# Pipelined layer stack: state-space scan, chunked attention, mixture-of-experts FFN

A Trainium2 kernel in raw Bass, and a series of changes to it. Each change is traced through the code, then its result is given.

`run_block` emits one program per engine; all but the sync engine's walk the FFN chunks in steps (in the setup block ACT and DVE walk weight splits instead), and `interleave` slips the side stages `Finish`, `Ssm`, `Pre`, `Att` and `Head` between the steps by slot number, lowest first and list order on ties. The FFN takes its gate and mix products from three `pg` banks that `gate_bank` hands out in a ring, its up products from two `pu` banks, and sums the down products in `pd`. The side stages share the two `side_ps` banks: `take` waits for `bank_free` of the use two before, `fill` raises `bank_full`, and the reading engine raises `bank_free`. With the form "tanh", ACT writes tanh(g/2) into `h_b`, DVE turns it into (h + 1)·g and raises `gated`, and DVE then multiplies it by the up product. Inside a block semaphore counts alone order the engines, and every block ends by clearing them between two barriers.

## The inputs

The reference program's inputs, by name, type and shape:

~~~text
L0_attn_a_x: float32 [8, 512, 128]
L0_attn_a_W_in: float32 [128, 128]
L0_attn_a_Kx: float32 [64, 1, 3]
L0_attn_a_Kz: float32 [64, 1, 3]
L0_attn_a_W_xproj: float32 [24, 64]
L0_attn_a_W_dt: float32 [64, 8]
L0_attn_a_b_dt: float32 [64]
L0_attn_a_A_log: float32 [64, 8]
L0_attn_a_D: float32 [64]
L0_attn_a_W_out: float32 [128, 128]
L0_attn_b_Wq: float32 [128, 128]
L0_attn_b_bq: float32 [128]
L0_attn_b_Wk: float32 [128, 128]
L0_attn_b_bk: float32 [128]
L0_attn_b_Wv: float32 [128, 128]
L0_attn_b_bv: float32 [128]
L0_attn_b_Wo: float32 [128, 128]
L0_attn_b_bo: float32 [128]
L0_ffn_w_router: float32 [128, 8]
L0_ffn_w_gating: float32 [128, 8]
L0_ffn_w_gate: float32 [8, 128, 512]
L0_ffn_w_up: float32 [8, 128, 512]
L0_ffn_w_down: float32 [8, 512, 128]
~~~

## The kernel

This version passes the check below. Parts that the changes do not touch are left out, as marked.

~~~python
import contextlib
import numpy as np
import concourse.bass as bass
from concourse import mybir
from concourse.alu_op_type import AluOpType as ALU
F32 = mybir.dt.float32
F32R = mybir.dt.float32r
ACT = mybir.ActivationFunctionType
AX = mybir.AxisListType.X
B, L, D = 8, 512, 128
P = 128
TT = L // P
INNER, DSTATE, DTRANK = 64, 8, 8
KT = INNER * DSTATE // P
HEADS, HD = 16, 8
CHUNK, LEFT = 10, 25
QT = 100
NQT = -(-L // QT)
KW = QT + LEFT + 1
E, F = 8, 512
NCH = E * F // P
CPE = F // P
LAG = 4
HH_SSM, HH_ATT = (0, 1, 2, 3), (0, 1, 2, 3)
FORM_SSM, FORM_ATT = "tanh", "tanh"
PACE = 2
EPS = 1e-5
NEG = -1e30
_COLS = {}
DBG = {}
def _layout():
    at = 0
    for name, n in (("w_bc", 16), ("w_dtx", 128), ("w_dt", 128), ("w_q", 128), ("w_k", 128), ("w_v", 128),
                    ("w_in", 128), ("k_conv", 3),
                    ("b_dt", 1), ("a_log", KT), ("d_skip", 1), ("w_out_y", 128), ("w_out_z", 128),
                    ("w_route", 2 * E), ("b_q", 4), ("b_k", 4),
                    ("b_v", 128), ("w_o", 128), ("b_o", 128), ("ident", 128),
                    ("mask", KW), ("sel", E), ("lo_ssm", 1), ("lo_q", 1),
                    ("lo_k", 1)):
        _COLS[name] = (at, n)
        at += n
    return at
NPACK = _layout()
NRAW = _COLS["w_in"][0]
def build(nc, x_d, pack_d, wg_d, wu_d, wd_d, out_d):
    ctx = contextlib.ExitStack()
    with ctx:
        def sb(name, shape, dt=F32):
            return ctx.enter_context(nc.sbuf_tensor(name, shape, dt))
        def sem(name):
            s = ctx.enter_context(nc.semaphore(name))
            sems.append(s)
            return s
        sems = []
        pack = sb("pack", [P, NPACK - NRAW])
        def pk(name):
            at, n = _COLS[name]
            return pack[:, at - NRAW:at - NRAW + n] if at >= NRAW else raw[:, at:at + n]
# ... lines 59 to 101 left out
        NU = 8 * KW
# ... lines 103 to 113 left out
        XW = L + 2
# ... lines 115 to 120 left out
        pg = [ctx.enter_context(nc.psum_tensor(f"pg{i}", [P, L], F32)) for i in range(3)]
        pu = [ctx.enter_context(nc.psum_tensor(f"pu{i}", [P, L], F32)) for i in range(2)]
        pd = ctx.enter_context(nc.psum_tensor("pd", [P, L], F32))
        side_ps = [ctx.enter_context(nc.psum_tensor(f"ps{i}", [P, L], F32)) for i in range(2)]
# ... lines 125 to 145 left out
            def __init__(self, eng, s):
                self.eng, self.s, self.n = eng, s, 0
            def count(self, ins):
                self.n += 1
                ins.then_inc(self.s, 1)
            def wait(self):
                self.eng.wait_ge(self.s, self.n)
            def __call__(self, ins):
                self.count(ins)
                self.wait()
        class Banks:
            def __init__(self):
                self.n = {}
                self.sf = {}; self.sr = {}
            def take(self, pe, name):
                u = self.n[name] = len(self.n)
                self.sf[u] = DBG.get("pe")
                if u >= 2:
                    pe.wait_ge(bank_free[u % 2], u // 2)
                return side_ps[u % 2]
            def ps(self, name):
                return side_ps[self.n[name] % 2]
            def fill(self, ins, name):
                ins.then_inc(bank_full[self.n[name] % 2], 1)
            def wait(self, eng, name):
                u = self.n[name]
                eng.wait_ge(bank_full[u % 2], u // 2 + 1)
            def free(self, ins, name):
                self.sr[self.n[name]] = DBG.get("cur")
                ins.then_inc(bank_free[self.n[name] % 2], 1)
            def wait_free(self, eng, name):
                u = self.n[name]
                eng.wait_ge(bank_free[u % 2], u // 2 + 1)
        def split3(out, w, x_parts, first=True, last=True):
            nc.tensor.matmul(out, w[0], x_parts[0], start=first, stop=False)
            nc.tensor.matmul(out, w[0], x_parts[1], start=False, stop=False)
            return nc.tensor.matmul(out, w[1], x_parts[0], start=False, stop=last)
        def pairs(rows_d):
            return rows_d.rearrange("(i r) l d -> i r l d", r=2)
        def rows(x):
            return x[:, :, :].rearrange("p t d -> p (t d)")
# ... lines 187 to 190 left out
        def norm_dve(dve, link, kind, k, x, xn):
# ... lines 192 to 199 left out
            for t in range(TT):
                nc.vector.tensor_scalar(xn[:, t, :], x[:, t, :], mv[:, t, 0:1], rstd[:, t:t + 1],
                                        ALU.subtract, ALU.mult).then_inc(out, 1)
        def norm_pool(pool, link, kind, k):
            stats, rstd_done, _ = ln_sems[kind]
            pool.wait_ge(stats, TT * (k + 1))
            link(nc.gpsimd.tensor_scalar(rstd[:, :], mv[:, :, 1], EPS, None, ALU.add))
            nc.gpsimd.tensor_tensor(rstd[:, :], rstd[:, :], half[:, :], ALU.pow).then_inc(rstd_done, 1)
        def norm_pe(pe, b, kind, k, name, xn):
            ps = b.take(pe, name)
            pe.wait_ge(ln_sems[kind][2], TT * (k + 1))
            for t in range(TT):
                last = nc.tensor.transpose(ps[:, t * P:(t + 1) * P], xn[:, t, :], ident)
            b.fill(last, name)
        class Finish:
            @staticmethod
            def programs():
                return dict(pe=Finish.pe, dve=Finish.dve)
            @staticmethod
            def pe(pe, link, b, ph, k):
                yield ph.o
                name = (ph, "fin")
                ps = b.take(pe, name)
                if not ph.first:
                    pe.wait_ge(ffn_ready, ph.m)
                for t in range(TT):
                    last = nc.tensor.transpose(ps[:, t * P:(t + 1) * P], ffn_out[:, t * P:(t + 1) * P], ident)
                b.fill(last, name)
            @staticmethod
            def dve(dve, link, b, ph, k):
                yield ph.o
                name, (src, dst) = (ph, "fin"), ph.fin
                b.wait(dve, name)
                b.free(nc.vector.tensor_tensor(rows(dst), b.ps(name)[:, :], rows(src), ALU.add), name)
                b.wait_free(dve, name)
        class Head:
            @staticmethod
            def programs():
                return dict(pe=Head.pe, act=Head.act, dve=Head.dve, pool=Head.pool)
            @staticmethod
            def at(ph):
                return ph.t_head
            @staticmethod
# ... lines 243 to 262 left out
            def act(act, link, b, ph, k):
# ... lines 264 to 266 left out
                ps = b.ps((ph, "ln2"))
                nc.scalar.copy(fx[slot][:, :], ps[:, :]).then_inc(fx_f32, 1)
                nc.scalar.copy(fxh[slot][:, :], ps[:, :]).then_inc(fx_hi, 1)
                yield t0 + 5
                b.wait_free(act, (ph, "route"))
# ... lines 272 to 310 left out
            def pool(pool, link, b, ph, k):
                yield ph.t_head
                norm_pool(pool, link, "ffn_ln", k)
        class Ssm:
            @staticmethod
            def programs():
                return dict(pe=Ssm.pe, act=Ssm.act, dve=Ssm.dve, pool=Ssm.pool)
            @staticmethod
            def pe(pe, link, b, ph, k0):
                yield 2
                norm_pe(pe, b, "ssm_ln", k0, (ph, "ln1"), xn_arena)
                yield 4
                ps = b.take(pe, (ph, "win"))
                b.wait_free(pe, (ph, "ln1"))
                b.fill(nc.tensor.matmul(ps[:, :], pk("w_in"), sxT, start=True, stop=True), (ph, "win"))
                yield 8
                pe.wait_ge(xs_done, k0 + 1)
                ps = b.take(pe, (ph, "dt"))
                for v in range(2):
                    last = nc.tensor.matmul(ps[:, :], wdt[v][:, :], xs, start=v == 0, stop=v == 1)
                b.fill(last, (ph, "dt"))
                for k in range(KT):
                    for w, name in ((0, (ph, "b", k)), (DSTATE, (ph, "c", k))):
                        yield 8 + 3 * k + (1.5 if w else 0)
                        ps = b.take(pe, name)
                        for v in range(2):
                            last = nc.tensor.matmul(ps[:, :],
                                                    wbc[v][:, w + 2 * k:w + 2 * k + 2, :].rearrange("p a b -> p (a b)"),
                                                    xs, start=v == 0, stop=v == 1)
                        b.fill(last, name)
                yield 23
                ps = b.take(pe, (ph, "proj"))
                pe.wait_ge(y_done, KT * (k0 + 1))
                for t in range(TT):
                    out = ps[:, t * P:(t + 1) * P]
                    nc.tensor.matmul(out, tot[:, t * P:(t + 1) * P], pk("w_out_y"), start=True, stop=False)
                    last = nc.tensor.matmul(out, zb[0:INNER, t * P:(t + 1) * P], pk("w_out_z")[0:INNER, :],
                                            start=False, stop=True)
                b.fill(last, (ph, "proj"))
            @staticmethod
            def act(act, link, b, ph, k0):
# ... lines 352 to 355 left out
                b.wait_free(act, (ph, "win"))
                nc.scalar.activation(xb2[0:INNER, :], cv[0:INNER, :], ACT.Silu).then_inc(silu_x, 1)
                nc.scalar.activation(xb2[INNER:P, :], cv[0:INNER, :], ACT.Silu).then_inc(silu_x, 1)
                nc.scalar.activation(zb[0:INNER, :], cv[INNER:P, :], ACT.Silu).then_inc(silu_x, 1)
                act.wait_ge(silu_x, 3 * k0 + 2)
                nc.scalar.activation(xsm, xb2, ACT.Copy, scale=pk("lo_ssm")).then_inc(xs_m, 1)
                for k in range(KT):
                    yield 9 + 3 * k
                    if k >= 1:
                        act.wait_ge(scan_done, KT * k0 + k)
                    b.wait(act, (ph, "b", k))
                    b.free(nc.scalar.activation(btile, b.ps((ph, "b", k))[:, :], ACT.Tanh), (ph, "b", k))
                    yield 10 + 3 * k
                    if k >= 2:
                        act.wait_ge(y_done, KT * k0 + k - 1)
                    b.wait(act, (ph, "c", k))
                    b.free(nc.scalar.activation(ctile[:, k % 2, :], b.ps((ph, "c", k))[:, :], ACT.Tanh, scale=-1.0),
                           (ph, "c", k))
                    if k == 0:
                        yield 10
                        b.wait_free(act, (ph, "dt"))
                        link(nc.scalar.activation(delta, delta, ACT.Exp))
                        nc.scalar.activation(delta, delta, ACT.Ln, bias=1.0).then_inc(dt_soft, 1)
                        act.wait_ge(delta_done, k0 + 1)
                    if k in (0, 2):
# ... lines 381 to 387 left out
            def dve(dve, link, b, ph, k0):
                yield 0
                dve.wait_ge(raw_loaded, 16 * (k0 + 1))
                for s in norm_dve(dve, link, "ssm_ln", k0, x_raw, xn_arena):
                    yield s
                yield 5
                b.wait(dve, (ph, "win"))
                ps, kc = b.ps((ph, "win")), pk("k_conv")
                link(nc.vector.tensor_scalar(cv, ps[:, :], kc[:, 1:2], None, ALU.mult))
                link(nc.vector.scalar_tensor_tensor(cv[:, 1:L], ps[:, 0:L - 1], kc[:, 0:1], cv[:, 1:L], ALU.mult, ALU.add))
                b.free(nc.vector.scalar_tensor_tensor(cv[:, 0:L - 1], ps[:, 1:L], kc[:, 2:3], cv[:, 0:L - 1],
                                                      ALU.mult, ALU.add), (ph, "win"))
                yield 7
                dve.wait_ge(xs_m, k0 + 1)
                nc.vector.tensor_tensor(xs, xb2, xsm.bitcast(F32), ALU.subtract).then_inc(xs_done, 1)
                yield 8.5
                b.wait(dve, (ph, "dt"))
                b.free(nc.vector.tensor_scalar(delta, b.ps((ph, "dt"))[:, :], pk("b_dt"), 20.0, ALU.add, ALU.min),
                       (ph, "dt"))
                yield 10
                dve.wait_ge(dt_soft, k0 + 1)
                nc.vector.tensor_scalar(delta, delta, 1e-4, 1.0, ALU.max, ALU.min).then_inc(delta_done, 1)
                for k in range(KT):
                    yield 11 + 3 * k
                    d = dec[:, k % 2, :]
                    dve.wait_ge(dec_exp, KT * k0 + k + 1)
                    link(nc.vector.tensor_scalar(d, d, 1e-4, 1.0, ALU.max, ALU.min))
                    dve.wait_ge(bx_done, KT * k0 + k + 1)
                    link(nc.vector.scalar_tensor_tensor(btile, d, 1.0, btile, ALU.subtract, ALU.mult))
                    nc.vector.tensor_tensor_scan(d, d, btile, 0.0, ALU.mult, ALU.add).then_inc(scan_done, 1)
                    if k == 0:
                        yield 13
                        dve.wait_ge(y_part, k0 + 1)
                        nc.vector.scalar_tensor_tensor(tot, xb2, pk("d_skip"), ctile[:, 0, :], ALU.mult,
                                                       ALU.add).then_inc(y_done, 1)
                yield 23
                b.wait(dve, (ph, "proj"))
# ... lines 425 to 429 left out
            def pool(pool, link, b, ph, k0):
                yield 0
                norm_pool(pool, link, "ssm_ln", k0)
                for k in range(KT):
                    yield 10 + 3 * k
                    b.wait_free(pool, (ph, "b", k))
                    nc.gpsimd.tensor_tensor(btile, btile, xb2, ALU.mult).then_inc(bx_done, 1)
                    yield 12 + 3 * k
                    b.wait_free(pool, (ph, "c", k))
                    pool.wait_ge(scan_done, KT * k0 + k + 1)
                    c = ctile[:, k % 2, :]
                    if k == 0:
                        nc.gpsimd.tensor_tensor(c, c, dec[:, 0, :], ALU.mult).then_inc(y_part, 1)
                    else:
                        link(nc.gpsimd.tensor_tensor(c, c, dec[:, k % 2, :], ALU.mult))
                        pool.wait_ge(y_done, KT * k0 + k)
                        nc.gpsimd.tensor_tensor(tot, tot, c, ALU.add).then_inc(y_done, 1)
        class Pre:
            @staticmethod
            def programs():
                return dict(pe=Pre.pe, act=Pre.act, dve=Pre.dve, pool=Pre.pool)
            @staticmethod
            def pe(pe, link, b, ph, k):
                t0 = ph.t_pre
                yield t0 + 2
                norm_pe(pe, b, "att_ln", k, (ph, "ln3"), xn_out)
                for g in range(4):
                    yield t0 + 5.5 + g
                    if g == 0:
                        b.wait_free(pe, (ph, "ln3"))
                    for w, name in ((wq, (ph, "q", g)), (wk, (ph, "k", g))):
                        ps = b.take(pe, name)
                        wa = [w[v][:, g, :, :, :].rearrange("p a b c -> p (a b c)") for v in range(2)]
                        b.fill(split3(ps[:, :], wa, (axh[:, 0:L], axl[:, 0:L])), name)
            @staticmethod
            def act(act, link, b, ph, k):
                t0 = ph.t_pre
                yield t0 + 3
                b.wait(act, (ph, "ln3"))
                nc.scalar.copy(axh[:, 0:L], b.ps((ph, "ln3"))[:, :]).then_inc(x_hi, 1)
                for g in range(4):
                    yield t0 + 5.5 + g
                    for j, v in enumerate("qk"):
                        b.wait(act, (ph, v, g))
                        dst = q3[:, g, :] if v == "q" else k3[:, g, 0:L]
                        nc.scalar.activation(dst, b.ps((ph, v, g))[:, :], ACT.Identity,
                                             bias=bq_lo[:, 4 * j + g:4 * j + g + 1], scale=pk("lo_" + v)).then_inc(q_lo_m, 1)
            @staticmethod
            def dve(dve, link, b, ph, k):
                t0 = ph.t_pre
                yield t0
                for s in norm_dve(dve, link, "att_ln", k, x2, xn_out):
                    yield t0 + s
                yield t0 + 4
                dve.wait_ge(x_hi, k + 1)
                b.free(nc.vector.tensor_tensor(axl[:, 0:L], b.ps((ph, "ln3"))[:, :], axh[:, 0:L].bitcast(F32),
                                               ALU.subtract), (ph, "ln3"))
                for g in range(4):
                    yield t0 + 5.5 + g
                    for j, v in enumerate("qk"):
                        dve.wait_ge(q_lo_m, 8 * k + 2 * g + j + 1)
                        dst = q3[:, g, :] if v == "q" else k3[:, g, 0:L]
                        b.free(nc.vector.scalar_tensor_tensor(dst, b.ps((ph, v, g))[:, :], pk("b_" + v)[:, g:g + 1],
                                                              dst.bitcast(F32), ALU.add, ALU.subtract), (ph, v, g))
            @staticmethod
            def pool(pool, link, b, ph, k):
                yield ph.t_pre
                norm_pool(pool, link, "att_ln", k)
        UNITS = [(i, p) for i in range(NQT) for p in range(2)]
        NUNIT = len(UNITS)
        def size(i):
            nq = min(QT, L - i * QT)
            left = LEFT if i else 0
            return nq, nq + left, i * QT - left, LEFT - left
        class Att:
            @staticmethod
            def programs():
                return dict(pe=Att.pe, act=Att.act, dve=Att.dve, pool=Att.pool)
            @staticmethod
            def at(ph, n):
                return ph.t_att + 1 + n * PACE
            @staticmethod
            def end(ph):
                return Att.at(ph, NUNIT + 1)
            @staticmethod
            def pe(pe, link, b, ph, k):
# ... lines 516 to 529 left out
                def scores(n):
                    i, p = UNITS[n]
                    nq, nk, k0, _ = size(i)
                    nke = nk + nk % 2
                    for rr in range(2):
                        r, name = 2 * p + rr, (ph, "s", n, rr)
                        ps = b.take(pe, name)
                        for g in range(4):
                            last = nc.tensor.matmul(ps[0:nq, g * KW:g * KW + nke],
                                                    q3[32 * r:32 * r + 32, g, i * QT:i * QT + nq],
                                                    k3[32 * r:32 * r + 32, g, k0:k0 + nke], start=True, stop=True)
                        b.fill(last, name)
                yield at(0)
                if ph.m > 0 or ph.pre:
                    b.wait_free(pe, ph.pre_ends[0])
                    b.wait_free(pe, ph.pre_ends[1])
                scores(0)
                for n in range(NUNIT):
                    i, p = UNITS[n]
                    nq, nk, _, _ = size(i)
                    if n + 1 < NUNIT:
                        yield at(n + 1)
                        scores(n + 1)
                    yield at(n + 2) - 0.5
                    pe.wait_ge(s_exp, NUNIT * k + n + 1)
                    for rr in range(2):
                        name = (ph, "t", n, rr)
                        ps = b.take(pe, name)
                        for g in range(4):
                            last = nc.tensor.transpose(ps[0:nk, g * QT:g * QT + nq], s_u[n % 2][0:nq, rr, g, 0:nk],
                                                       ident[0:nq, 0:nq])
                        b.fill(last, name)
                    yield at(n + 2)
                    name = (ph, "o", n)
                    ps = b.take(pe, name)
                    b.wait_free(pe, (ph, "t", n, 0))
                    b.wait_free(pe, (ph, "t", n, 1))
                    if n == 0:
                        b.wait_free(pe, (ph, "v", 1))
                    for rr in range(2):
                        for g in range(4):
                            h = 4 * g + 2 * p + rr
                            last = nc.tensor.matmul(ps[0:nq, (rr * 4 + g) * 9:(rr * 4 + g + 1) * 9],
                                                    pt_u[0:nk, rr, g, 0:nq], v_t[0:nk, i, h, :], start=True, stop=True)
                    b.fill(last, name)
                yield Att.end(ph) + 1
                ps = b.take(pe, (ph, "attT"))
                b.wait_free(pe, (ph, "o", NUNIT - 1))
# ... lines 578 to 645 left out
                def normalised(n):
                    i, p = UNITS[n]
                    nq = size(i)[0]
                    name = (ph, "o", n)
                    b.wait(dve, name)
                    ps = b.ps(name)[0:nq, 0:72].rearrange("p (r g e) -> p r g e", r=2, g=4)
                    link(nc.vector.reciprocal(rinv[0:nq, :, :], ps[:, :, :, HD]))
                    b.free(nc.vector.tensor_tensor(
                        att[0:nq, i, :].rearrange("p (g r e) -> p r g e", g=4, r=4)[:, 2 * p:2 * p + 2, :, :],
                        ps[:, :, :, 0:HD], rinv[0:nq, :, :].unsqueeze(3).broadcast_to([nq, 2, 4, HD]), ALU.mult), name)
# ... lines 656 to 669 left out
            def pool(pool, link, b, ph, k):
# ... lines 671 to 673 left out
                nc.gpsimd.tensor_tensor(x2[:, :, :], x2[:, :, :], pk("b_o").unsqueeze(1).broadcast_to([P, TT, D]),
                                        ALU.add).then_inc(x2_bias, 1)
                for n in range(NUNIT):
                    i, p = UNITS[n]
# ... lines 678 to 680 left out
                    for rr in range(2):
                        u = s_u[n % 2][0:nq, rr, :, 0:nk]
                        ins = nc.gpsimd.tensor_tensor(u, u, smax[0:nq, rr, :].unsqueeze(2).broadcast_to([nq, 4, nk]),
                                                      ALU.subtract)
                        if rr == 0:
                            link(ins)
                        else:
                            ins.then_inc(s_sub, 1)
        class Phase:
            def __init__(self, main=None, fin=None, ssm=False, pre=False, att=False, slot=0, x_out=None,
                         load=None, store=None, form="silu", hh_act=(), t_pre=0, t_att=0, t_head=0):
                self.main, self.fin, self.ssm, self.pre, self.att = main, fin, ssm, pre, att
                self.slot, self.x_out, self.load, self.store = slot, x_out, load, store
                self.form, self.hh_act = form, hh_act
                self.t_pre, self.t_att, self.t_head = t_pre, t_att, t_head
                if att:
                    self.t_head = Att.end(self) + 2
            def stages(self):
                out = []
                for on, cls, k in ((self.fin, Finish, 0), (self.ssm, Ssm, self.ssm_n), (self.pre, Pre, self.pre_n - 1),
                                   (self.att, Att, self.att_n), (self.x_out is not None, Head, self.head_n)):
                    if on:
                        out.append((cls, k))
                return out
        def run_block(phases, setup=False):
            b = Banks()
            counts = dict(ssm=0, pre=0, att=0, head=0, store=0)
            for m, ph in enumerate(phases):
                ph.m, ph.first, ph.o = m, m == 0, 0 if m == 0 else 5
                ph.ssm_n, ph.att_n, ph.head_n = counts["ssm"], counts["att"], counts["head"]
                counts["ssm"] += ph.ssm
                counts["pre"] += ph.pre
                counts["att"] += ph.att
# ... lines 714 to 720 left out
            NC = NCH * len(mains)
# ... lines 722 to 728 left out
            uses = {v: k for k, v in ring.items()}
            def of(c):
                return phases[c // NCH]
            def hh_eng(c):
                return "act" if c % 4 in of(c).hh_act else "dve"
            def hh_count(c):
                return sum(hh_eng(x) == hh_eng(c) for x in range(c + 1))
            def reads(c):
                n = sum(of(x).form == of(c).form for x in range(c + 1))
                return (gate_done, c + 1) if of(c).form == "silu" else (gated, n)
            def w_part(j, v):
                return (wg, wu, wd)[j // E][v][:, CPE * (j % E):CPE * (j % E + 1), :].rearrange("p a b -> p (a b)")
            def interleave(engine, eng, link, steps):
                streams = []
                def place(ph, slot):
                    return NCH * ph.m + (min(slot, NCH - 1) if ph.m < len(phases) - 1 else slot)
                for ph in phases:
                    for cls, k in ph.stages():
                        if engine in cls.programs():
                            gen = cls.programs()[engine](eng, link, b, ph, k)
                            streams.append([place(ph, next(gen)), ph, gen])
                def run(c):
                    DBG["cur"] = c; DBG[engine] = c
                    while streams:
                        first = min(streams, key=lambda s: s[0])
                        if first[0] > c:
                            return
                        DBG["cur"] = first[0]; DBG[engine] = first[0]
                        slot = next(first[2], None)
                        if slot is None:
                            streams.remove(first)
                        else:
                            first[0] = max(first[0], place(first[1], slot))
                for c, step in enumerate(steps):
                    rest = step()
                    for _ in rest or ():
                        run(c)
                    run(c + 0.5)
                run(10 ** 6)
            with nc.Block() as block:
                @block.tensor
                def _(pe):
                    def gate_bank(use):
                        n = ring[use]
                        if n >= 3:
                            kind, x = uses[n - 3]
                            if kind == "g":
                                pe.wait_ge(*reads(x))
                            else:
                                pe.wait_ge(xe_done, x + 1)
                        return pg[n % 3]
                    def mix(e):
                        main = of(CPE * e).main
                        ps = gate_bank(("mix", e))
                        if e % E == 0 and e > 0:
                            b.wait_free(pe, (phases[e // E - 1], "mixT"))
                        nc.tensor.matmul(ps[:, :], sel[32 * main:32 * main + 2 * E, e % E:e % E + 1].broadcast_to([2 * E, P]),
                                         cwT[main], start=True, stop=True).then_inc(mix_full, 1)
                    def chunk(c):
                        if c < NC:
                            main = of(c).main
                            if c % NCH == 0 and c:
                                b.wait_free(pe, (phases[c // NCH - 1], "ln2"))
                            ps = gate_bank(("g", c))
                            split3(ps[:, :], [w[:, c % NCH, :] for w in wg], (fxh[main][:, :], fxl[main][:, :])).then_inc(g_full, 1)
                        for e in (c // CPE, c // CPE + 1):
                            if ("mix", e) in ring and ((c == CPE * e and e % E == 0) or (c == CPE * e - 2 and e % E)):
                                mix(e)
                        d = c - 1
                        if 0 <= d < NC:
                            e = d // CPE
                            if d >= 2:
                                pe.wait_ge(h_done, d - 1)
                            if d % CPE == 0:
                                pe.wait_ge(xel_done, e + 1)
                            split3(pu[d % 2][:, :], [w[:, d % NCH, :] for w in wu],
                                   (xeh[:, e % 2, :], xel[:, e % 2, :])).then_inc(u_full, 1)
                        yield
                        d = c - LAG
                        if 0 <= d < NC:
                            if d % NCH == 0 and d:
                                pe.wait_ge(ffn_ready, d // NCH)
                            pe.wait_ge(hl_done, d + 1)
                            split3(pd[:, :], [w[:, d % NCH, :] for w in wd], (hh_b[:, d % 3, :], hl_b[:, d % 3, :]),
                                   first=d % NCH == 0, last=d % NCH == NCH - 1).then_inc(down_done, 1)
                    if setup:
                        pe.wait_ge(packed, 32)
                        nc.tensor.matmul(pg[0][:, 0:P], pk("w_dtx")[0:DTRANK, :], pk("w_dt")[0:DTRANK, :],
                                         start=True, stop=True).then_inc(wdt_full, 1)
                        pe.wait_ge(w_small, 1)
                    interleave("pe", pe, None, [lambda c=c: chunk(c) for c in range(steps_n)])
                @block.sync
                def _(sp):
# ... lines 822 to 824 left out
                    for m, ph in enumerate(phases):
                        if ph.load is not None:
# ... lines 827 to 830 left out
                            if ph.fin:
                                b.wait_free(sp, (ph, "fin"))
                            sp.dma_start(ph.x_out[:, :, :], src).then_inc(res_loaded, 16)
                        if setup:
                            for j in range(3 * E):
# ... lines 836 to 842 left out
                        if ph.store is not None:
                            b.wait_free(sp, (ph, "fin"))
                            sp.dma_start(pairs(out_d)[ph.store[0]][ph.store[1]].rearrange("(t p) d -> p t d", p=P), ph.fin[1][:, :, :]).then_inc(stored, 16)
                    if counts["store"]:
                        sp.wait_ge(stored, 16 * counts["store"])
                @block.scalar
                def _(act):
                    link = Chain(act, act_step)
                    def chunk(c):
                        if (c - LAG) % NCH == 0 and c >= NCH:
                            out_of(c // NCH - 1)
                        if c < NC:
                            act.wait_ge(g_full, c + 1)
                            if c >= 3:
                                act.wait_ge(hl_done, c - 2)
                            ps = pg[ring[("g", c)] % 3]
                            if of(c).form == "silu":
                                nc.scalar.activation(h_b[:, c % 3, :], ps[:, :], ACT.Silu).then_inc(gate_done, 1)
                            else:
                                nc.scalar.activation(h_b[:, c % 3, :], ps[:, :], ACT.Tanh, scale=0.5).then_inc(gate_done, 1)
                        if c % CPE == (3 if c % NCH != 0 else 0) and (c + 1) % NCH and c < NC or c < NC and c % NCH == 0:
                            e = c // CPE if c % NCH == 0 else c // CPE + 1
                            act.wait_ge(xe_done, e + 1)
                            if e >= 2:
                                act.wait_ge(u_full, CPE * (e - 1))
                            nc.scalar.copy(xeh[:, e % 2, :], xe[:, :]).then_inc(xeh_done, 1)
                        d = c - 2
                        if 0 <= d < NC and hh_eng(d) == "act":
                            act.wait_ge(h_done, d + 1)
                            if d >= 3:
                                act.wait_ge(down_done, d - 2)
                            nc.scalar.copy(hh_b[:, d % 3, :], h_b[:, d % 3, :]).then_inc(hh_done["act"], 1)
                    def out_of(m):
                        act.wait_ge(down_done, NCH * (m + 1))
                        if phases[m].fin:
                            b.wait(act, (phases[m], "fin"))
                        scale = 1.0 if phases[m].form == "silu" else 0.5
                        nc.scalar.mul(ffn_out[:, :], pd[:, :], scale).then_inc(ffn_ready, 1)
                    def split_w(j):
                        act.wait_ge(w_loaded[j % 3], 16 * (j // 3 + 1))
                        nc.scalar.copy(w_part(j, 0), h_b[:, j % 3, :]).then_inc(w_hi, 1)
                    if setup:
                        act.wait_ge(w_prep, 1)
                        link(nc.scalar.activation(neg_a[:, :], neg_a[:, :], ACT.Exp, scale=-1.0))
                        nc.scalar.activation(neg_a[:, :], neg_a[:, :], ACT.Ln, bias=1.0).then_inc(w_prep, 1)
                    steps = [lambda j=j: split_w(j) for j in range(3 * E)] if setup else [lambda c=c: chunk(c) for c in range(steps_n)]
                    interleave("act", act, link, steps)
                @block.vector
                def _(dve):
                    link = Chain(dve, dve_step)
                    def expert_in(e):
                        dve.wait_ge(mix_full, e + 1)
                        if e >= 1:
                            dve.wait_ge(xel_done, e)
                        nc.vector.tensor_tensor(xe[:, :], pg[ring[("mix", e)] % 3][:, :], fx[of(CPE * e).main][:, :],
                                                ALU.mult).then_inc(xe_done, 1)
                    def chunk(c):
                        if c < NC and of(c).form == "tanh":
                            h = h_b[:, c % 3, :]
                            dve.wait_ge(gate_done, c + 1)
                            nc.vector.scalar_tensor_tensor(h, h, 1.0, pg[ring[("g", c)] % 3][:, :], ALU.add,
                                                           ALU.mult).then_inc(gated, 1)
                        d = c - 1
                        if 0 <= d < NC:
                            h = h_b[:, d % 3, :]
                            dve.wait_ge(*reads(d))
                            dve.wait_ge(u_full, d + 1)
                            nc.vector.tensor_tensor(h, pu[d % 2][:, :], h, ALU.mult).then_inc(h_done, 1)
                        for e in (c // CPE, c // CPE + 1):
                            if ("mix", e) in ring and ((c == CPE * e and e % E == 0) or (c == CPE * e - 2 and e % E)):
                                expert_in(e)
                        d = c - 2
                        if 0 <= d < NC and hh_eng(d) == "dve":
                            dve.wait_ge(h_done, d + 1)
                            if d >= 3:
                                dve.wait_ge(down_done, d - 2)
                            nc.vector.tensor_copy(hh_b[:, d % 3, :], h_b[:, d % 3, :]).then_inc(hh_done["dve"], 1)
                    def split_w(j):
                        dve.wait_ge(w_hi, j + 1)
                        nc.vector.tensor_tensor(w_part(j, 1), h_b[:, j % 3, :], w_part(j, 0).bitcast(F32),
                                                ALU.subtract).then_inc(w_lo, 1)
                    def small_weights():
                        def both(dst, src):
                            link(nc.vector.tensor_copy(dst[0], src))
                            link(nc.vector.tensor_tensor(dst[1], src, dst[0].bitcast(F32), ALU.subtract))
# ... lines 928 to 944 left out
                        link(nc.vector.scalar_tensor_tensor(neg_a[:, :], pk("a_log"), 0.0, neg_a[:, :], ALU.max, ALU.add))
                        nc.vector.tensor_scalar(neg_a[:, :], neg_a[:, :], -1.0, -1e-4, ALU.mult, ALU.add).then_inc(w_small, 1)
                        dve.wait_ge(w_small, 1)
                    if setup:
# ... lines 949 to 954 left out
                    def chunk(c):
                        if c % CPE == 3 and (c + 1) % NCH and c < NC or c < NC and c % NCH == 0:
                            e = c // CPE if c % NCH == 0 else c // CPE + 1
                            pool.wait_ge(xeh_done, e + 1)
                            nc.gpsimd.tensor_tensor(xel[:, e % 2, :], xe[:, :], xeh[:, e % 2, :].bitcast(F32),
                                                    ALU.subtract).then_inc(xel_done, 1)
                        d = c - 2
                        if 0 <= d < NC:
                            pool.wait_ge(hh_done[hh_eng(d)], hh_count(d))
                            nc.gpsimd.tensor_tensor(hl_b[:, d % 3, :], h_b[:, d % 3, :], hh_b[:, d % 3, :].bitcast(F32),
                                                    ALU.subtract).then_inc(hl_done, 1)
                    if setup:
                        link(nc.gpsimd.memset(half[:, :], -0.5))
                        for buf in (axh[:, L:XW], axl[:, L:XW], k3[:, :, L:XW]):
                            link(nc.gpsimd.memset(buf.bitcast(F32), 0.0))
                    interleave("pool", pool, link, [lambda c=c: chunk(c) for c in range(steps_n)])
            for name, u in b.n.items():
                if u >= 2 and b.sr[u - 2] is not None and b.sr[u - 2] > b.sf[u]:
                    print("BANK", name[1:], "at", b.sf[u], "old read at", b.sr[u - 2], [n[1:] for n, v in b.n.items() if v == u - 2])
            nc.all_engine_barrier()
            nums = sorted(s.num for s in sems)
            nc.gpsimd.sem_clear(range(nums[0], nums[-1] + 1))
            nc.all_engine_barrier()
        T_SSM, T_ATT = dict(t_head=24), dict(t_att=0, t_head=24)
        def ssm_phase(load):
            return Phase(main=0, fin=(x1, x2), ssm=True, pre=True, slot=1, x_out=x1, load=load, t_pre=17,
                         hh_act=HH_SSM, form=FORM_SSM, **T_SSM)
        def att_phase(store):
            return Phase(main=1, fin=(x3, x3), att=True, slot=0, x_out=x3, store=store, hh_act=HH_ATT, form=FORM_ATT,
                         **T_ATT)
        run_block([Phase(ssm=True, slot=0, x_out=x2, load=(0, 0), **T_SSM)], setup=True)
        run_block([Phase(main=0, ssm=True, slot=1, x_out=x1, load=(0, 1), hh_act=HH_SSM, form=FORM_SSM, **T_SSM),
                   Phase(main=1, fin=(x2, x2), pre=True, att=True, slot=0, x_out=x3, t_pre=6, t_att=15, t_head=42,
                         hh_act=HH_ATT, form=FORM_ATT)])
        with nc.Fori(0, B // 2 - 1) as j:
            run_block([ssm_phase((j + 1, 0)), att_phase((j, 0)), ssm_phase((j + 1, 1)), att_phase((j, 1))])
        run_block([Phase(main=0, fin=(x1, x2), pre=True, att=True, slot=1, x_out=x1, t_pre=1, t_att=10, t_head=37,
                         hh_act=HH_ATT, form=FORM_ATT),
                   Phase(main=1, fin=(x3, x3), store=(B // 2 - 1, 0))])
        run_block([Phase(fin=(x1, x1), store=(B // 2 - 1, 1))])
def _pack(w):
    out = np.zeros((P, NPACK), np.float32)
    def put(name, a):
        at, n = _COLS[name]
        a = np.asarray(a)
        out[:a.shape[0], at:at + a.shape[1]] = a
# ... lines 1001 to 1033 left out
def kernel(**inputs):
    import concourse.bacc as bacc
    from concourse.bass_utils import run_bass_kernel_spmd as run
    w = {k: np.asarray(v) for k, v in inputs.items()}
    arrays = {"x": w["L0_attn_a_x"], "pack": _pack(w), "w_gate": w["L0_ffn_w_gate"],
              "w_up": w["L0_ffn_w_up"], "w_down": w["L0_ffn_w_down"]}
    nc = bacc.Bacc("TRN2", target_bir_lowering=False, num_devices=1)
    aps = [nc.dram_tensor("in_" + n, a.shape, F32, kind="ExternalInput").ap() for n, a in arrays.items()]
    out = nc.dram_tensor("out", (B, L, D), F32, kind="ExternalOutput").ap()
    build(nc, *aps, out)
    r = run(nc, [{"in_" + n: np.ascontiguousarray(a) for n, a in arrays.items()}], core_ids=[0])
    return r.results[0]["out"]
~~~

## The check

Each version is built for the chip and then run in the instruction-level simulator with its race detector on. The run must end, and the outputs must be finite and agree with the reference within bounds. A version can fail by a data race (a PSUM bank conflict among them), a semaphore race, a deadlock, NaN or inf, wrong values, a read of memory that it has not written, or a refusal by the build. The simulator fills memory that was never written with NaN and refuses most reads of bytes that still belong to an earlier tile.

## Change 1, to the kernel above

~~~diff
--- before.py
+++ after.py
@@ -485,7 +485,7 @@
                 b.free(nc.vector.tensor_tensor(axl[:, 0:L], b.ps((ph, "ln3"))[:, :], axh[:, 0:L].bitcast(F32),
                                                ALU.subtract), (ph, "ln3"))
                 for g in range(4):
-                    yield t0 + 5.5 + g
+                    yield t0 + 6 + g
                     for j, v in enumerate("qk"):
                         dve.wait_ge(q_lo_m, 8 * k + 2 * g + j + 1)
                         dst = q3[:, g, :] if v == "q" else k3[:, g, 0:L]
~~~

The change moves only the DVE step that finishes q and k in `Pre.dve` from `t0 + 5.5 + g` to `t0 + 6 + g`. Two things are to be checked: whether DVE, with `Ssm` and `Pre` both placed at slot 23, frees the bank `(ph, "proj")` reuses before waiting for `proj`, and whether each `bank_free` increment still arrives in the order of PE's `take` calls.

`Ssm.dve` resumes at `yield 23` and `Pre.dve` resumes for `g` = 0 at 17 + 6 = 23. The keys are equal, `min` keeps list order, and `stages` puts `Ssm` in front, so DVE waits for proj before it frees q 0 or k 0. In the first `Fori` phase PE has made 13 takes through ln3; q 0 is use 13, k 0 use 14, both at slot 22.5, and proj is use 15 at 23.

Use 15 shares bank 1 with use 13. Its take waits for `bank_free[1]` >= 7, and only six uses of that bank have been freed. DVE holds the seventh behind `bank_full[1]` >= 8, which only proj's last matmul can raise. PE waits for DVE and DVE for PE.

As for order, `take` waits for `u // 2` frees, so a use is filled, and later freed, only after all earlier uses of its bank. No increment overtakes another; one is missing. ACT, unmoved, finishes k 0 and then stops at slot 23.5 for q 1, use 16, which PE takes behind proj.

Verdict: it deadlocks.

Result: the version deadlocked.

~~~text
DeadlockException: Deadlock detected!
simulate(): machine quiescent with 19 timeline(s) still parked — deadlock:
  core 0 I-12239: parked on SemWait { wait: SyncWait { sync_type: semaphore, id: 129, ant_name: Some("bank_free1"), wait_mode: sem_ge_imm, wait_value: Some(17), wait_reg: None }, receive_overhead_ns: 0 }
  core 0 I-3894: parked on SemWait { wait: SyncWait { sync_type: semaphore, id: 129, ant_name: Some("bank_free1"), wait_mode: sem_ge_imm, wait_value: Some(7), wait_reg: None }, receive_overhead_ns: 12 }
  core 0 I-6534: parked on SemWait { wait: SyncWait { sync_type: semaphore, id: 126, ant_name: Some("bank_full0"), wait_mode: sem_ge_imm, wait_value: Some(9), wait_reg: None }, receive_overhead_ns: 8 }
[cut]
~~~

## Change 2, to the kernel above

~~~diff
--- before.py
+++ after.py
@@ -905,7 +905,11 @@
                         d = c - 1
                         if 0 <= d < NC:
                             h = h_b[:, d % 3, :]
-                            dve.wait_ge(*reads(d))
+                            dve.wait_ge(gate_done, d + 1)
+                            if of(d).form == "tanh":
+                                nc.vector.scalar_tensor_tensor(h, h, 1.0, pg[ring[("g", d)] % 3][:, :], ALU.add,
+                                                               ALU.mult).then_inc(gated, 1)
+                                dve.wait_ge(*reads(d))
                             dve.wait_ge(u_full, d + 1)
                             nc.vector.tensor_tensor(h, pu[d % 2][:, :], h, ALU.mult).then_inc(h_done, 1)
                         for e in (c // CPE, c // CPE + 1):
@@ -977,7 +981,7 @@
             nc.all_engine_barrier()
         T_SSM, T_ATT = dict(t_head=24), dict(t_att=0, t_head=24)
         def ssm_phase(load):
-            return Phase(main=0, fin=(x1, x2), ssm=True, pre=True, slot=1, x_out=x1, load=load, t_pre=17,
+            return Phase(main=0, fin=(x1, x2), ssm=True, pre=True, slot=1, x_out=x1, load=load, t_pre=16,
                          hh_act=HH_SSM, form=FORM_SSM, **T_SSM)
         def att_phase(store):
             return Phase(main=1, fin=(x3, x3), att=True, slot=0, x_out=x3, store=store, hh_act=HH_ATT, form=FORM_ATT,
~~~

The change adds a tanh gating step for chunk `d = c - 1` on DVE, and sets `t_pre` to 16 in `ssm_phase`. Two things are to be checked: whether each chunk of `h_b` receives the `(h + 1) * pg` update exactly once, and whether the `gated` count from `reads` is reached only after the last read of the `pg` bank that `gate_bank` hands out.

The first block of DVE's `chunk`, under `if c < NC and of(c).form == "tanh"`, is kept, and the new block issues the same `scalar_tensor_tensor` for `d = c - 1`. Chunk 0 is gated in step 0 and again in step 1. `h_b` then holds ((h + 1)·g + 1)·g, a wrong value, which shows only when the outputs are compared.

`reads(0)` is `(gated, 1)`. In the order of PE's calls, `("g", 0)`, `("mix", 0)`, `("g", 1)` and `("g", 2)` are uses 0 to 3 of three banks, so `("g", 2)` gets `pg[0]` again once `gated` >= 1. DVE's step 0 raises that 1. Step 1 gates chunk 1, then reads `pg[0]` a second time for chunk 0. PE's other wait before chunk 2, `xel_done` >= 1, also reaches back only to step 0.

So PE's matmul may write `pg[0]` during the second read. The PSUM page of the Trainium skill says the hardware does not arbitrate this. It happens in the second `run_block`, ahead of any `ssm_phase`, so `t_pre=16` plays no part.

Verdict: it fails with a data race.

Result: the version failed with a data race.

~~~text
PsumBankConflict: PSUM bank conflict (core 0): PE WRITE(pg0) and the earlier DVE READ(pg0) both use PSUM bank 0, partitions 0-31, and nothing orders them: the earlier instruction is DVE instruction #124 and engine PE is only synchronized with DVE instructions through #114. Two engines may not access one 2048-byte PSUM bank within the same 32-partition quadrant at the same time, reads included and whether or not their bytes overlap (here partitions 0-127 on DVE and 0-127 on PE): the bank is one single-ported RAM per partition and the hardware does not arbitrate. On trn2 the NEFF runs to completion and NRT reports TRAINIUM_NC_ERROR_TYPE_PSUM_COLLISION (NRT_EXEC_COMPLETED_WITH_ERR, code 1004), a colliding read can return corrupted data and a colliding Activation or DVE write is mostly dropped; measured for every pairing of a PE write, an Activation read or write and a DVE read or write in one block, clean across quadrants and across banks. Order the two with a semaphore wait, or put them on different banks. (neuron-cc's scheduler fences such pairs, in a pass concourse does not run; Tile serializes the accesses to each PSUM bank.)
[cut]
~~~

## Change 3, to the kernel above

~~~diff
--- before.py
+++ after.py
@@ -753,7 +753,6 @@
                         first = min(streams, key=lambda s: s[0])
                         if first[0] > c:
                             return
-                        DBG["cur"] = first[0]; DBG[engine] = first[0]
                         slot = next(first[2], None)
                         if slot is None:
                             streams.remove(first)
@@ -897,15 +896,14 @@
                         nc.vector.tensor_tensor(xe[:, :], pg[ring[("mix", e)] % 3][:, :], fx[of(CPE * e).main][:, :],
                                                 ALU.mult).then_inc(xe_done, 1)
                     def chunk(c):
-                        if c < NC and of(c).form == "tanh":
-                            h = h_b[:, c % 3, :]
-                            dve.wait_ge(gate_done, c + 1)
-                            nc.vector.scalar_tensor_tensor(h, h, 1.0, pg[ring[("g", c)] % 3][:, :], ALU.add,
-                                                           ALU.mult).then_inc(gated, 1)
                         d = c - 1
                         if 0 <= d < NC:
                             h = h_b[:, d % 3, :]
-                            dve.wait_ge(*reads(d))
+                            dve.wait_ge(gate_done, d + 1)
+                            if of(d).form == "tanh":
+                                nc.vector.scalar_tensor_tensor(h, h, 1.0, pg[ring[("g", d)] % 3][:, :], ALU.add,
+                                                               ALU.mult).then_inc(gated, 1)
+                                dve.wait_ge(*reads(d))
                             dve.wait_ge(u_full, d + 1)
                             nc.vector.tensor_tensor(h, pu[d % 2][:, :], h, ALU.mult).then_inc(h_done, 1)
                         for e in (c // CPE, c // CPE + 1):
~~~

The change moves the DVE tanh gating from chunk `c` to `d = c - 1`, just before the multiply by `pu`, and drops a `DBG` update. Two things are to be checked: whether every `gated` wait in `gate_bank` is met by a DVE step that needs no later PE work, and whether `pg` and `h_b` still hold chunk `d` when the delayed gating reads them.

PE asks for `pg` in the order `("g", 0)`, `("mix", 0)`, `("g", 1)`, `("g", 2)`, `("mix", 1)`, with one mix per step at most and mixes two or more steps apart. The use three back is never newer than chunk `c - 2`, so step `c` on PE needs no more than `gated` >= c - 1, which DVE now raises in step `c - 1`. Before that, DVE needs `gate_done` >= c - 1, from ACT's step `c - 2`, and its own step `c - 2`: `u_full` >= c - 2 and `mix_full`, both issued in PE's step `c - 2`. From PE, its printed side steps need fills of the same slot or earlier; their waits on ACT and Pool are unchanged. PE has issued all of its part before step `c`.

The gating waits for `gate_done` >= d + 1, so ACT has finished with the bank, and only the gating raises the count that releases it. ACT rewrites `h_b[:, d % 3, :]` in step `d + 3` after `hl_done` >= d + 1, which follows `h_done`, which follows `reads(d)`. The old block is gone, so each chunk is gated once. `DBG` feeds only a `print`.

Verdict: it passes the check.

Result: the version passed the check.

## Change 4, on top of change 3

~~~diff
--- before.py
+++ after.py
@@ -331,7 +331,7 @@
                 b.fill(last, (ph, "dt"))
                 for k in range(KT):
                     for w, name in ((0, (ph, "b", k)), (DSTATE, (ph, "c", k))):
-                        yield 8 + 3 * k + (1.5 if w else 0)
+                        yield 8 + 3 * k + (w > 0)
                         ps = b.take(pe, name)
                         for v in range(2):
                             last = nc.tensor.matmul(ps[:, :],
@@ -365,7 +365,6 @@
                         act.wait_ge(scan_done, KT * k0 + k)
                     b.wait(act, (ph, "b", k))
                     b.free(nc.scalar.activation(btile, b.ps((ph, "b", k))[:, :], ACT.Tanh), (ph, "b", k))
-                    yield 10 + 3 * k
                     if k >= 2:
                         act.wait_ge(y_done, KT * k0 + k - 1)
                     b.wait(act, (ph, "c", k))
@@ -400,7 +399,7 @@
                 yield 7
                 dve.wait_ge(xs_m, k0 + 1)
                 nc.vector.tensor_tensor(xs, xb2, xsm.bitcast(F32), ALU.subtract).then_inc(xs_done, 1)
-                yield 8.5
+                yield 9
                 b.wait(dve, (ph, "dt"))
                 b.free(nc.vector.tensor_scalar(delta, b.ps((ph, "dt"))[:, :], pk("b_dt"), 20.0, ALU.add, ALU.min),
                        (ph, "dt"))
@@ -454,7 +453,7 @@
                 yield t0 + 2
                 norm_pe(pe, b, "att_ln", k, (ph, "ln3"), xn_out)
                 for g in range(4):
-                    yield t0 + 5.5 + g
+                    yield t0 + 5 + g
                     if g == 0:
                         b.wait_free(pe, (ph, "ln3"))
                     for w, name in ((wq, (ph, "q", g)), (wk, (ph, "k", g))):
@@ -468,7 +467,7 @@
                 b.wait(act, (ph, "ln3"))
                 nc.scalar.copy(axh[:, 0:L], b.ps((ph, "ln3"))[:, :]).then_inc(x_hi, 1)
                 for g in range(4):
-                    yield t0 + 5.5 + g
+                    yield t0 + 5 + g
                     for j, v in enumerate("qk"):
                         b.wait(act, (ph, v, g))
                         dst = q3[:, g, :] if v == "q" else k3[:, g, 0:L]
@@ -485,7 +484,7 @@
                 b.free(nc.vector.tensor_tensor(axl[:, 0:L], b.ps((ph, "ln3"))[:, :], axh[:, 0:L].bitcast(F32),
                                                ALU.subtract), (ph, "ln3"))
                 for g in range(4):
-                    yield t0 + 5.5 + g
+                    yield t0 + 5 + g
                     for j, v in enumerate("qk"):
                         dve.wait_ge(q_lo_m, 8 * k + 2 * g + j + 1)
                         dst = q3[:, g, :] if v == "q" else k3[:, g, 0:L]
@@ -693,8 +692,6 @@
                 self.slot, self.x_out, self.load, self.store = slot, x_out, load, store
                 self.form, self.hh_act = form, hh_act
                 self.t_pre, self.t_att, self.t_head = t_pre, t_att, t_head
-                if att:
-                    self.t_head = Att.end(self) + 2
             def stages(self):
                 out = []
                 for on, cls, k in ((self.fin, Finish, 0), (self.ssm, Ssm, self.ssm_n), (self.pre, Pre, self.pre_n - 1),
@@ -753,6 +750,7 @@
                         first = min(streams, key=lambda s: s[0])
                         if first[0] > c:
                             return
+                        DBG["cur"] = first[0]; DBG[engine] = first[0]
                         slot = next(first[2], None)
                         if slot is None:
                             streams.remove(first)
@@ -975,7 +973,7 @@
             nc.all_engine_barrier()
         T_SSM, T_ATT = dict(t_head=24), dict(t_att=0, t_head=24)
         def ssm_phase(load):
-            return Phase(main=0, fin=(x1, x2), ssm=True, pre=True, slot=1, x_out=x1, load=load, t_pre=17,
+            return Phase(main=0, fin=(x1, x2), ssm=True, pre=True, slot=1, x_out=x1, load=load, t_pre=16,
                          hh_act=HH_SSM, form=FORM_SSM, **T_SSM)
         def att_phase(store):
             return Phase(main=1, fin=(x3, x3), att=True, slot=0, x_out=x3, store=store, hh_act=HH_ATT, form=FORM_ATT,
~~~

The change retimes `Ssm` and `Pre` slots, restores a `DBG` update, sets `t_pre` to 16 and stops deriving `t_head` from `Att.end`. Two things are to be checked: whether in `att_phase` every `Head` step at `t_head=24` follows the `Att` steps it depends on in each engine's order, and whether the `side_ps` takes for `b`, `c` and `dt` are met by frees issued without circular waits.

`stages` starts `Head` for a phase whose `x_out` is set, and `Head.at` returns `ph.t_head`. `NUNIT` is 12 and `PACE` 2, so `Att.end(ph)` is `t_att` + 27, and PE takes `(ph, "attT")` at `Att.end(ph) + 1`. In `att_phase` that is slot 28, while `Head` now stands at 24; the deleted line put it at 29. `interleave` runs the lower slot first, so `Head` normalises `x_out` ahead of the attention output that makes it.

This is met first in the second `run_block`. Its phase with `x_out=x3`, `t_att=15` and `t_head=42` has `Att.end` = 42 and attT at 43, against `Head` at 42. Earlier phases have `x_out` of x2 and x1, filled by `load`; this one has no `load`, so x3 holds nothing until attention is projected. `Head` reads x3 unwritten. In `att_phase` it would read an old x3.

The side banks are not at fault: c 0, taken at slot 9, reuses dt's bank, and DVE frees dt at slot 9 needing nothing later from PE than `u_full` >= 9, issued at the start of PE's step 9.

Verdict: it reads memory that it has not written, or goes out of bounds.

Result: the version read memory that it had not written, or went out of bounds.

~~~text
RuntimeError: Attempt to read data for sbuf tensor x3 (id: 29) accessed memory that's uninitialized
~~~
